# A change to a kernel

A Trainium2 kernel in raw Bass. Each change is traced through the code before it is run; then its result is given, and at the end why.

## The inputs

The reference program's inputs, by name, type and shape:

~~~text
x: float32 [8, 112, 256]
ctx_1024: float32 [8, 375, 256]
L0_attn_W_qk: float32 [256, 256]
L0_attn_W_v: float32 [256, 256]
L0_attn_alibi_slope: float32 [1]
L0_xattn_Wk: float32 [256, 256]
L0_xattn_Wv: float32 [256, 256]
L0_xattn_bv: float32 [256]
L0_xattn_Wq: float32 [256, 256]
L0_xattn_bq: float32 [256]
L0_xattn_Wo: float32 [256, 256]
L0_xattn_bo: float32 [256]
L0_ffn_gate_w: float32 [8, 256]
L0_ffn_gate_b: float32 [8]
L0_ffn_expert_bias: float32 [8]
L0_ffn_w1: float32 [8, 256, 1024]
L0_ffn_b1: float32 [8, 1024]
L0_ffn_w2: float32 [8, 1024, 256]
L0_ffn_b2: float32 [8, 256]
~~~

## The kernel

This version passes the check below. Parts that the changes do not touch are left out, as marked.

~~~python
from contextlib import ExitStack
import concourse.bass as bass
from concourse import mybir
F32 = mybir.dt.float32
BF16 = mybir.dt.bfloat16
F16 = mybir.dt.float16
I32 = mybir.dt.int32
U32 = mybir.dt.uint32
ALU = mybir.AluOpType
ACT = mybir.ActivationFunctionType
AX = mybir.AxisListType
P = 128
MASKED = -1.0e30
EPS = 1e-5
DROP = 4096
def decoder_layer(nc, x, ctx_in, w_qk, w_v, slope, wk, w_xv, bv, wq, bq, wo, bo,
                  gate_w, gate_b, expert_bias, w1, b1, w2, b2, out):
    B, S, D = x.shape
    SK = ctx_in.shape[1]
    E, _, F = w1.shape
    DC = D // P
    KC = 3
    SP_ = SK // KC
    FC = F // P
    FH = F // 2
    N = B * S
    TILES = -(-N // P)
    SLOTS = TILES + E - 1
    COLS = SLOTS + 2
    WE = 2 * DC * F
    BR = F + D
    SCALE = float(D) ** -0.5
    assert S <= P and SP_ * KC == SK and SP_ <= P and DC == 2 and FC * D == DC * F
    with ExitStack() as stack:
        def sb(name, shape, dt=F32):
            return stack.enter_context(nc.sbuf_tensor(name, shape, dt))
        def sem(name):
            return stack.enter_context(nc.semaphore(name))
        x2_rows = nc.dram_tensor("x2_rows", [N, D], F32, kind="Internal").ap()
        bias_parts = nc.dram_tensor("bias_parts", [3, E, BR], BF16, kind="Internal").ap()
        w_ex = sb("w_ex", [P, E * WE])
        bias_rows = sb("bias_rows", [P, E * BR], BF16)
        ident = sb("ident", [P, P])
        ones = sb("ones", [P, P])
# ... lines 45 to 49 left out
        wqk_s = sb("wqk_s", [P, DC, D])
        wvT = sb("wvT", [P, DC, D])
        a_x = sb("a_x", [P, DC, D])
        m_x = sb("m_x", [P, DC, D])
        c_x = sb("c_x", [P, DC])
        b_x = sb("b_x", [S, D])
        gwT = sb("gwT", [P, DC, E])
        gb = sb("gb", [S, E])
        shared = sb("shared", [P, 4480])
        raw = shared[:, 0:5 * DC * D].rearrange("p (n c d) -> p n c d", n=5, c=DC)
        raw_wv, raw_wo, raw_wq, raw_wk, raw_xv = (raw[:, n] for n in range(5))
        woT = shared[:, 2560:3072].rearrange("p (c d) -> p c d", c=DC)
        bst = shared[0:E, 3072:3072 + BR]
        gw_raw = sb("gw_raw", [E, D])
        gb_raw = sb("gb_raw", [S, 2, E])
        bq_col = sb("bq_col", [P, DC])
        bv_col = sb("bv_col", [P, DC])
        bv_wide = sb("bv_wide", [P, DC, S])
        bo_row = sb("bo_row", [1, D])
        slope_c = sb("slope_c", [S, 1])
        xw = [sb(f"xw{u}", [S, D]) for u in range(2)]
# ... lines 71 to 73 left out
        y1 = sb("y1", [S, D])
        x1 = sb("x1", [S, D])
        x1b = [sb(f"x1b{u}", [S, D]) for u in range(2)]
        x2 = sb("x2", [S, D])
        x2T = sb("x2T", [P, DC, S])
        cw_own = sb("cw_own", [SP_, KC, D])
        late = [(E - 1) * WE]
        def borrow(rows, *shape):
            n = shape[0] * (shape[1] if len(shape) == 2 else 1)
            v = w_ex[0:rows, late[0]:late[0] + n]
            late[0] += n
            assert late[0] <= E * WE
            return v.rearrange("p (a b) -> p a b", b=shape[1]) if len(shape) == 2 else v
        cw = [cw_own, borrow(SP_, KC, D)]
        xT = borrow(P, DC, S)
        gT = borrow(P, DC, S)
        uT = borrow(P, DC, S)
        x1T = borrow(P, DC, S)
# ... lines 92 to 97 left out
        st = sb("st", [P, 64])
        logit = sb("logit", [S, B, E])
        rt = sb("rt", [S, 2200])
        bpart = rt[0:E, 0:3 * BR // 2].bitcast(BF16).rearrange("p (n f) -> p n f", n=3)
# ... lines 102 to 119 left out
        bank = [stack.enter_context(nc.psum_tensor(f"bank{n}", [P, 512], F32)) for n in range(8)]
        def cols2(b, n=S):
            return bank[b][:, 0:DC * n].rearrange("p (c n) -> p c n", c=DC)
        names = """x_in0 x_in1 ctx_in0 ctx_in1 wqk_in wv_in weights_in small_in experts_in ident_ready ones_ready
            alibi_flat alibi_ready wide_ready tables_ready
            wvT_psum wvT_ready woT_psum woT_ready gwT_psum gwT_ready a_psum a_ready m_psum m_ready c_psum
            c_ready bx_psum bx_ready bias_split bias_stored bias_in bias_zeroed
# ... lines 127 to 133 left out
            hT0_psum hT1_psum hT0_ready hT1_ready y3_psum y3_ready y3_bn y3_agg y3_stats y3_rstd o_ready
            scattered0 scattered1 passed""".split()
        s = {n: sem(n) for n in names}
        x_in = [s["x_in0"], s["x_in1"]]
        c_in = [s["ctx_in0"], s["ctx_in1"]]
        gathered = [s["gathered0"], s["gathered1"]]
        scattered = [s["scattered0"], s["scattered1"]]
        idx_ready = [s["idx_ready0"], s["idx_ready1"]]
        oidx_ready = [s["oidx_ready0"], s["oidx_ready1"]]
        def wait(e, name, n):
            if not (isinstance(n, int) and n <= 0):
                e.wait_ge(s[name], n)
        def waited(e):
            e.sem_inc(s["passed"], 1)
        class Step:
            def __init__(self, t, u):
                self.t, self.u = t, u
                self.n = 2 * t + u
                self.a, self.b, self.c, self.d, self.g = (self.batch(k) for k in range(5))
            def batch(self, k):
                n = self.n - k
                return n if not isinstance(n, int) or 0 <= n < B else None
            def half(self, k):
                side = (self.u - k) % 2
                return side, self.t + (self.u - k - side) // 2
        STAGES = 5
        FULL = -(-(STAGES - 1) // 2)
        def run_steps(e, step, between=None):
            for n in range(2 * FULL):
                if between:
                    between(n)
                step(Step(n // 2, n % 2))
            with e.Fori(FULL, B // 2) as t:
                for u in range(2):
                    step(Step(t, u))
            for n in range(B, B + STAGES - 1):
                step(Step(n // 2, n % 2))
        block = stack.enter_context(nc.Block())
        @block.sync
        def _(sp):
            def load_x(k, step):
                side, before = step.half(k)
                if not (isinstance(before, int) and before == 0):
                    sp.wait_ge(s["y1_ready"], step.n - k - 1)
                sp.dma_start(xw[side][:, :], x[bass.ds(step.n - k, 1), :, :].rearrange("o s d -> (o s) d")).then_inc(x_in[side], 16)
            def load_ctx(k, step):
                side, before = step.half(k)
                if not (isinstance(before, int) and before == 0):
                    sp.wait_ge(s["ccT_psum"], step.n - k - 1)
                sp.dma_start(cw[side].rearrange("p c d -> p (c d)") if side else cw[side][:, :, :].rearrange("p c d -> p (c d)"),
                             ctx_in[bass.ds(step.n - k, 1), :, :].rearrange("o (p c) d -> (o p) (c d)", c=KC)).then_inc(c_in[side], 16)
            def load_weight(dst, src, name):
                sp.dma_start(dst, src.rearrange("(c p) e -> p c e", p=P)).then_inc(s[name], 16)
            def step(p):
                if p.g is not None:
                    sp.wait_ge(s["x2_ready"], p.g + 1)
                    sp.dma_start(x2_rows[bass.ds(p.g * S, S), :], x2[:, :]).then_inc(s["x2_stored"], 16)
                if p.batch(1) is not None and not (isinstance(p.n, int) and p.n < 3):
                    load_ctx(1, p)
                if p.batch(-1) is not None and not (isinstance(p.n, int) and p.n < 1):
                    load_x(-1, p)
            sp.sem_inc(s["x2_stored"], 16)
            load_x(0, Step(0, 0))
            load_weight(wqk_s[:, :, :], w_qk, "wqk_in")
            load_weight(raw_wv, w_v, "wv_in")
            load_x(0, Step(0, 1))
            for dst, src in ((raw_wo, wo), (raw_wq, wq), (raw_wk, wk), (raw_xv, w_xv)):
                load_weight(dst, src, "weights_in")
            load_ctx(0, Step(0, 0))
            load_ctx(0, Step(0, 1))
            for n in range(2 * FULL):
                step(Step(n // 2, n % 2))
            with sp.Fori(FULL, B // 2 - 1) as t:
                for u in range(2):
                    step(Step(t, u))
            for n in range(B - 2, B + STAGES - 1):
                step(Step(n // 2, n % 2))
        @block.gpsimd
        def _(pool):
            pool.memset(ident[:, :], 0.0).then_inc(s["ident_ready"], 1)
            pool.wait_ge(s["ident_ready"], 1)
            pool.affine_select(out=ident[:, :], in_=ident[:, :], compare_op=ALU.not_equal, fill=1.0, base=0,
                               pattern=[[-1, P]], channel_multiplier=1).then_inc(s["ident_ready"], 1)
            def rstd(n, k, rows):
                pool.wait_ge(s[f"y{n}_stats"], k + 1)
                pool.tensor_tensor(st[0:rows, 8 * n + 2:8 * n + 3], st[0:rows, 8 * n + 2:8 * n + 3], st[0:rows, 40:41],
                                   ALU.pow).then_inc(s[f"y{n}_rstd"], 1)
            def add_bias(p):
                side, before = p.half(2)
                pool.wait_ge(s["x1_ready"], p.c + 1)
                if not (isinstance(before, int) and before == 0):
                    pool.wait_ge(s["y2_ready"], p.c - 1)
                pool.wait_ge(s["bx_ready"], 1)
                pool.tensor_tensor(x1b[side][:, :], x1[:, :], b_x[:, :], ALU.add).then_inc(s["x1b_ready"], 1)
            pool.iota(iota_i[:, 0:P], pattern=[[1, P]], base=0, channel_multiplier=-1).then_inc(s["ones_ready"], 1)
            pool.iota(iota_i[:, P:2 * P], pattern=[[1, P]], base=0, channel_multiplier=0).then_inc(s["ones_ready"], 1)
            pool.iota(iota_i[:, 2 * P:2 * P + B], pattern=[[S, B]], base=0, channel_multiplier=1).then_inc(s["ones_ready"], 1)
            pool.memset(st[:, 40:41], -0.5).then_inc(s["ones_ready"], 1)
            pool.memset(ones[:, :], 1.0).then_inc(s["ones_ready"], 1)
            pool.memset(ones3[:, :], 0.0).then_inc(s["ident_ready"], 1)
            pool.memset(ones16[:, :], 1.0).then_inc(s["ones_ready"], 1)
            pool.wait_ge(s["ident_ready"], 3)
            pool.memset(ones3[0:3, :], 1.0).then_inc(s["ones_ready"], 1)
            pool.wait_ge(s["ones_ready"], 7)
            pool.affine_select(out=low16[:, :], in_=ones16[:, :], compare_op=ALU.is_gt, fill=0.0, base=0,
                               pattern=[[1, P]], channel_multiplier=-1).then_inc(s["ones_ready"], 1)
            pool.wait_ge(s["alibi_flat"], 1)
            pool.affine_select(out=alibi[:, :], in_=alibi[:, :], compare_op=ALU.is_ge, fill=MASKED, base=0,
                               pattern=[[-1, S]], channel_multiplier=1).then_inc(s["alibi_ready"], 1)
            pool.memset(bias_rows[:, :].bitcast(F32), 0.0).then_inc(s["bias_zeroed"], 1)
            pool.wait_ge(s["bias_split"], 1)
            pool.dma_start(bias_parts.rearrange("n e f -> e n f"), bpart[:, :, :]).then_inc(s["bias_stored"], 16)
            pool.wait_ge(s["bias_stored"], 16)
            pool.wait_ge(s["bias_zeroed"], 1)
            pool.dma_start(bias_rows[0:3, :], bias_parts.rearrange("n e f -> n (e f)")).then_inc(s["bias_in"], 16)
            def step(p):
                if p.c is not None:
                    rstd(1, p.c, S)
                if p.g is not None:
                    rstd(2, p.g, S)
                if p.c is not None:
                    add_bias(p)
            run_steps(pool, step)
            last_row = pool.to_reg(N - 1)
            def gather(u, k):
                pool.wait_ge(idx_ready[u], k + 1)
                waited(pool)
                pool.indirect_dma_start(xg[u], None, x2_rows, bass.IndirectOffsetOnAxis(ap=idx_in[u][:, :].bitcast(U32), axis=0),
                                        bounds_check=last_row, oob_is_err=False).then_inc(gathered[u], 16)
            def keep(u, k):
                pool.wait_ge(gathered[u], 16 * (k + 1))
                pool.wait_ge(s["y3_ready"], 2 * k + u + 1)
                waited(pool)
                pool.tensor_scalar(x_keep, xg[u], 1.0, 0.0, ALU.mult, ALU.add).then_inc(s["kept"], 1)
                pool.wait_ge(s["xgT_psum"], 2 * k + u + 1)
            pool.wait_ge(s["x2_stored"], 16 * (B + 1))
# ... lines 270 to 273 left out
            with pool.Fori(0, SLOTS // 2) as t:
                for u in range(2):
                    with pool.If(2 * t + u < used):
                        keep(u, t)
                        gather(u, t + 1)
                        pool.wait_ge(s["y3_stats"], 2 * t + u + 1)
                        pool.tensor_tensor(st[:, 26:27], st[:, 26:27], st[:, 40:41], ALU.pow).then_inc(s["y3_rstd"], 1)
                        pool.wait_ge(s["o_ready"], 2 * t + u + 1)
                        pool.wait_ge(oidx_ready[u], t + 1)
# ... lines 283 to 291 left out
        def _(act):
            def load_expert(e):
                act.dma_start(w_ex[:, bass.ds(e * WE, WE // 2)].rearrange("p (c f) -> p c f", c=DC),
                              w1[bass.ds(e, 1), :, :].rearrange("o (c p) f -> p (o c) f", p=P)).then_inc(s["experts_in"], 16)
                act.dma_start(w_ex[:, bass.ds(e * WE + WE // 2, WE // 2)].rearrange("p (c d) -> p c d", c=FC),
                              w2[bass.ds(e, 1), :, :].rearrange("o (c p) d -> p (o c) d", p=P)).then_inc(s["experts_in"], 16)
            def copy(dst, src, scale=1.0):
                return act.activation(dst, src, ACT.Copy, scale=scale)
            def step(p):
                if not isinstance(p.n, int) or 1 <= p.n < B:
                    load_expert(p.n - 1)
                if p.b is not None:
                    act.wait_ge(s["pT_psum"], p.b + 1)
                    copy(pT[:, :], bank[1][0:S, 0:S]).then_inc(s["pT_ready"], 1)
                if p.d is not None:
                    act.wait_ge(s["pcT_psum"], p.d + 1)
                    copy(pcT[:, :, :], bank[2][0:SP_, 0:KC * S].rearrange("p (c n) -> p c n", c=KC)).then_inc(s["pcT_ready"], 1)
                if p.b is not None:
                    act.wait_ge(s["uT_psum"], p.b + 1)
                    copy(uT[:, :, :], cols2(4)).then_inc(s["uT_ready"], 1)
                if p.a is not None:
                    act.wait_ge(s["xT_psum"], p.a + 1)
                    copy(xT[:, :, :], cols2(0)).then_inc(s["xT_ready"], 1)
                if p.d is not None:
                    act.wait_ge(s["ccT_psum"], p.d + 1)
                    copy(ccT[:, :, :], cols2(1)).then_inc(s["ccT_ready"], 1)
                if p.c is not None:
                    act.wait_ge(s["x1T_psum"], p.c + 1)
                    copy(x1T[:, :, :], cols2(3)).then_inc(s["x1T_ready"], 1)
                if p.a is not None:
                    act.wait_ge(s["gT_psum"], p.a + 1)
                    copy(gT[:, :, :], cols2(0), SCALE).then_inc(s["gT_ready"], 1)
                if p.g is not None:
                    act.wait_ge(s["x2T_psum"], p.g + 1)
                    copy(x2T[:, :, :], cols2(7)).then_inc(s["x2T_ready"], 1)
                if p.c is not None:
                    act.wait_ge(s["cT_psum"], p.c + 1)
                    copy(cT[:, 0, :], bank[5][:, 0:SK]).then_inc(s["cT_ready"], 1)
                    act.wait_ge(s["rT_psum"], p.c + 1)
                    act.wait_ge(s["c_ready"], 1)
                    for d in range(DC):
                        act.activation(rT[:, d, :], cols2(2)[:, d, :], ACT.Identity, bias=c_x[:, d:d + 1]).then_inc(s["rT_ready"], 1)
                if p.a is not None:
                    act.wait_ge(s["sc_max"], p.a + 1)
                    act.activation(pr[:, :], sc[:, :], ACT.Exp, bias=st[0:S, 0:1], accum_out=st[0:S, 1:2]).then_inc(s["p_ready"], 1)
                if p.c is not None:
                    act.wait_ge(s["sc2_max"], p.c + 1)
                    act.activation(pc[:, :], bank[5][0:S, 0:SK], ACT.Exp, bias=st[0:S, 2:3], accum_out=st[0:S, 3:4]).then_inc(s["pc_ready"], 1)
            def between(n):
                if n != 1:
                    return
                act.wait_ge(s["wvT_psum"], 1)
                copy(wvT[:, :, :], bank[4][:, :].rearrange("p (c d) -> p c d", c=DC)).then_inc(s["wvT_ready"], 1)
                act.wait_ge(s["woT_psum"], 1)
                copy(woT, bank[5][:, :].rearrange("p (c d) -> p c d", c=DC)).then_inc(s["woT_ready"], 1)
                act.wait_ge(s["a_psum"], 1)
                copy(a_x[:, :, :], bank[6][:, :].rearrange("p (c d) -> p c d", c=DC), SCALE).then_inc(s["a_ready"], 1)
                act.wait_ge(s["gwT_psum"], 1)
                copy(gwT[:, :, :], bank[2][:, 0:DC * E].rearrange("p (c d) -> p c d", c=DC)).then_inc(s["gwT_ready"], 1)
                act.wait_ge(s["m_psum"], 1)
                copy(m_x[:, :, :], bank[7][:, :].rearrange("p (c d) -> p c d", c=DC)).then_inc(s["m_ready"], 1)
                act.wait_ge(s["c_psum"], 1)
                copy(c_x[:, :], bank[5][:, 0:DC], SCALE).then_inc(s["c_ready"], 1)
                act.wait_ge(s["bx_psum"], 1)
                copy(b_x[:, :], bank[6][0:S, 0:D]).then_inc(s["bx_ready"], 1)
            for dst, src in ((gw_raw[:, :], gate_w), (bst[:, 0:F], b1), (bst[:, F:BR], b2),
                             (gb_raw[:, 0, :], gate_b.partition_broadcast(S)),
                             (gb_raw[:, 1, :], expert_bias.partition_broadcast(S)),
                             (slope_c[:, :], slope.partition_broadcast(S)),
                             (bo_row[:, :], bo.rearrange("(o d) -> o d", o=1)),
                             (bq_col[:, :], bq.rearrange("(c p) -> p c", p=P)),
                             (bv_col[:, :], bv.rearrange("(c p) -> p c", p=P))):
                act.dma_start(dst, src, allow_slow_non_contiguous=True).then_inc(s["small_in"], 16)
            run_steps(act, step, between)
            act.wait_ge(s["out2_psum"], B)
            act.wait_ge(s["x2_ready"], B)
            load_expert(E - 1)
            def xg_evacuated(n):
                act.wait_ge(s["xgT_psum"], n + 1)
                copy(xgT, cols2(6, P)).then_inc(s["xgT_ready"], 1)
            xg_evacuated(0)
            act.wait_ge(s["used_ready"], 1)
            used = act.value_load(slots_used[0:1, 0:1], min_val=TILES, max_val=SLOTS)
            with act.Fori(0, SLOTS // 2) as t:
                for u in range(2):
                    n = 2 * t + u
                    with act.If(n < used):
# ... lines 379 to 383 left out
                        act.wait_ge(s["hT1_psum"], n + 1)
                        copy(hidT[:, FC // 2:FC, :], bank[3][:, :].rearrange("p (c n) -> p c n", c=FC // 2)).then_inc(s["hT1_ready"], 1)
        @block.vector
        def _(dve):
            done = [0]
            def link(ins):
                done[0] += 1
                ins.then_inc(s["route"], 1)
                dve.wait_ge(s["route"], done[0])
            dve.wait_ge(s["ones_ready"], 8)
            dve.wait_ge(s["small_in"], 16 * 9)
            dve.tensor_copy(num[:, :], iota_i[0:S, P:2 * P])
            dve.tensor_copy(num16[:, :], iota_i[0:S, P:2 * P])
            link(dve.tensor_copy(sc[:, :], iota_i[0:S, 0:S]))
            dve.tensor_scalar(alibi[:, :], sc[:, :], slope_c[:, 0:1], None, ALU.mult).then_inc(s["alibi_flat"], 1)
            dve.tensor_tensor(gb[:, :], gb_raw[:, 0, :], gb_raw[:, 1, :], ALU.add).then_inc(s["logit_ready"], 1)
            dve.tensor_copy(bv_wide[:, :, :], bv_col[:, :].unsqueeze(2).to_broadcast([P, DC, S])).then_inc(s["wide_ready"], 1)
            def ln_mean(n, y, rows, k):
                part = st[0:rows, 38 + 6 * n:44 + 6 * n]
                dve.wait_ge(s[f"y{n}_ready"], k + 1 + (n == 3))
                dve.bn_stats(part, y).then_inc(s[f"y{n}_bn"], 1)
            def ln_merge(n, rows, k):
                part = st[0:rows, 38 + 6 * n:44 + 6 * n]
                dve.wait_ge(s[f"y{n}_bn"], k + 1)
                waited(dve)
                dve.bn_aggr(st[0:rows, 8 * n + 1:8 * n + 3], part).then_inc(s[f"y{n}_agg"], 1)
            def ln_var(n, rows, k):
                dve.wait_ge(s[f"y{n}_agg"], k + 1)
                dve.tensor_scalar(st[0:rows, 8 * n + 2:8 * n + 3], st[0:rows, 8 * n + 2:8 * n + 3], EPS, None,
                                  ALU.add).then_inc(s[f"y{n}_stats"], 1)
            def ln_apply(n, dst, y, rows, k):
                dve.wait_ge(s[f"y{n}_rstd"], k + 1)
                return dve.tensor_scalar(dst, y, st[0:rows, 8 * n + 1:8 * n + 2], st[0:rows, 8 * n + 2:8 * n + 3],
                                         ALU.subtract, ALU.mult)
            def step(p):
                if p.b is not None:
                    dve.wait_ge(s["p_ready"], p.b + 1)
                    dve.reciprocal(st[0:S, 4:5], st[0:S, 1:2]).then_inc(s["p_inv"], 1)
                if p.d is not None:
                    dve.wait_ge(s["pc_ready"], p.d + 1)
                    dve.reciprocal(st[0:S, 5:6], st[0:S, 3:4]).then_inc(s["pc_inv"], 1)
                if p.c is not None:
                    if not (isinstance(p.c, int) and p.c == 0):
                        dve.wait_ge(s["x1b_ready"], p.c)
                    ln_apply(1, x1[:, :], y1[:, :], S, p.c).then_inc(s["x1_ready"], 1)
                if p.g is not None:
                    dve.wait_ge(s["x2_stored"], 16 * p.g + 16)
                    ln_apply(2, x2[:, :], y2[:, :], S, p.g).then_inc(s["x2_ready"], 1)
                if p.c is not None:
                    dve.wait_ge(s["cT_psum"], p.c + 1)
                    dve.tensor_copy(cT[:, 1, :], bank[6][:, 0:SK]).then_inc(s["cT_ready"], 1)
                if p.a is not None:
                    dve.wait_ge(s["sc_psum"], p.a + 1)
                    dve.wait_ge(s["alibi_ready"], 1)
                    dve.tensor_tensor(sc[:, :], bank[3][0:S, 0:S], alibi[:, :], ALU.add).then_inc(s["sc_biased"], 1)
                    dve.wait_ge(s["sc_biased"], p.a + 1)
                    dve.tensor_reduce(st[0:S, 0:1], sc[:, :], AX.X, ALU.max, negate=True).then_inc(s["sc_max"], 1)
                if p.g is not None:
                    dve.wait_ge(s["gate_psum"], p.g + 1)
                    dve.wait_ge(s["logit_ready"], 1)
                    dve.tensor_tensor(logit[:, bass.ds(p.g, 1), :].rearrange("p o e -> p (o e)"), bank[7][0:S, 0:E],
                                      gb[:, :], ALU.add).then_inc(s["logit_ready"], 1)
                if p.c is not None:
                    dve.wait_ge(s["sc2_psum"], p.c + 1)
                    dve.tensor_reduce(st[0:S, 2:3], bank[5][0:S, 0:SK], AX.X, ALU.max, negate=True).then_inc(s["sc2_max"], 1)
                if p.b is not None:
                    dve.wait_ge(s["out1_psum"], p.b + 1)
                    dve.wait_ge(s["p_inv"], p.b + 1)
                    dve.scalar_tensor_tensor(y1[:, :], bank[4][0:S, 0:D], st[0:S, 4:5], xw[p.half(1)[0]][:, :],
                                             ALU.mult, ALU.add).then_inc(s["y1_ready"], 1)
                    ln_mean(1, y1[:, :], S, p.b)
                if p.d is not None:
                    dve.wait_ge(s["out2_psum"], p.d + 1)
                    dve.wait_ge(s["pc_inv"], p.d + 1)
                    dve.wait_ge(s["x1b_ready"], p.d + 1)
                    dve.scalar_tensor_tensor(y2[:, :], bank[6][0:S, 0:D], st[0:S, 5:6], x1b[p.half(3)[0]][:, :],
                                             ALU.mult, ALU.add).then_inc(s["y2_ready"], 1)
                if p.b is not None:
                    ln_merge(1, S, p.b)
                if p.d is not None:
                    ln_mean(2, y2[:, :], S, p.d)
                if p.b is not None:
                    ln_var(1, S, p.b)
                if p.d is not None:
                    ln_merge(2, S, p.d)
                    ln_var(2, S, p.d)
            def between(n):
                if n != 1:
                    return
                hi, mid, low = (bpart[:, n, :] for n in range(3))
                link(dve.tensor_copy(hi, bst))
                link(dve.tensor_tensor(bst, bst, hi, ALU.subtract))
                link(dve.tensor_copy(mid, bst))
                link(dve.tensor_tensor(bst, bst, mid, ALU.subtract))
                dve.tensor_copy(low, bst).then_inc(s["bias_split"], 1)
            run_steps(dve, step, between)
            at = [0]
            def room(*shape):
                n = 1
                for d in shape:
                    n *= d
                v = rt[:, at[0]:at[0] + n]
                at[0] += n
                if len(shape) == 2:
                    v = v.rearrange("p (a b) -> p a b", b=shape[1])
                if len(shape) == 3:
                    v = v.rearrange("p (a b c) -> p a b c", b=shape[1], c=shape[2])
                return v
            order = [0]
            def do(ins, *after):
                order[0] += 1
                ins.then_inc(s["route2"], 1)
                return order[0]
            def need(n):
                dve.wait_ge(s["route2"], n)
            def rows(v, n):
                return v.unsqueeze(1).to_broadcast([S, n, v.shape[-1]])
            def cols(v, n):
                return v.unsqueeze(2).to_broadcast([S, v.shape[-1], n])
# ... lines 503 to 607 left out
        def _(pe):
            def mm(dst, lhsT, rhs, k, last):
                return pe.matmul(dst, lhsT, rhs, start=(k == 0), stop=(k == last))
            def project(dst, weights, act_T):
                for e in range(DC):
                    for d in range(DC):
                        last = mm(dst[:, e, :], weights[:, d, e * P:(e + 1) * P], act_T[:, d, :], d, DC - 1)
                return last
            def flip(b, src, rows):
                for d in range(DC):
                    last = pe.transpose(cols2(b, rows)[:, d, :], src[:, d * P:(d + 1) * P], ident[0:rows, 0:rows])
                return last
            def flip_weights(b, src):
                dst = bank[b][:, :].rearrange("p (c d) -> p c d", c=DC)
                for d in range(DC):
                    for e in range(DC):
                        last = pe.transpose(dst[:, d, e * P:(e + 1) * P], src[:, e, d * P:(d + 1) * P], ident[:, :])
                return last
            def step(p):
                if p.b is not None:
                    pe.wait_ge(s["p_ready"], p.b + 1)
                    pe.transpose(bank[1][0:S, 0:S], pr[:, :], ident[0:S, 0:S]).then_inc(s["pT_psum"], 1)
                if p.d is not None:
                    pe.wait_ge(s["pc_ready"], p.d + 1)
# ... lines 632 to 634 left out
                if p.b is not None:
                    pe.wait_ge(s["pT_ready"], p.b + 1)
                    if not (isinstance(p.b, int) and p.b == 0):
                        pe.wait_ge(s["y1_ready"], p.b)
                    for d in range(DC):
                        last = mm(cols2(4)[:, d, :], xw[p.half(1)[0]][:, d * P:(d + 1) * P], pT[:, :], 0, 0)
                    last.then_inc(s["uT_psum"], 1)
                if p.a is not None:
                    side, before = p.half(0)
                    pe.wait_ge(x_in[side], 16 * (before + 1))
                    flip(0, xw[side], S).then_inc(s["xT_psum"], 1)
                if p.d is not None:
                    side, _ = p.half(3)
                    pe.wait_ge(s["pcT_ready"], p.d + 1)
# ... lines 649 to 652 left out
                if p.c is not None:
                    pe.wait_ge(s["x1_ready"], p.c + 1)
                    pe.wait_ge(s["sc_biased"], p.c + 2 if p.batch(1) is not None else B)
                    flip(3, x1, S).then_inc(s["x1T_psum"], 1)
                if p.a is not None:
                    pe.wait_ge(s["xT_ready"], p.a + 1)
                    pe.wait_ge(s["wqk_in"], 16)
                    project(cols2(0), wqk_s, xT).then_inc(s["gT_psum"], 1)
                if p.g is not None:
                    pe.wait_ge(s["x2_ready"], p.g + 1)
                    pe.wait_ge(s["logit_ready"], p.g + 1)
                    flip(7, x2, S).then_inc(s["x2T_psum"], 1)
                if p.c is not None:
                    side, before = p.half(2)
# ... lines 667 to 699 left out
                        last = mm(bank[6][0:S, 0:D], ccT[:, d, :], m_x[:, d, :], d, DC - 1)
                    last.then_inc(s["out2_psum"], 1)
            def between(n):
                if n != 1:
                    return
                pe.wait_ge(s["wv_in"], 16)
                flip_weights(4, raw_wv).then_inc(s["wvT_psum"], 1)
                pe.wait_ge(s["weights_in"], 16 * 4)
                flip_weights(5, raw_wo).then_inc(s["woT_psum"], 1)
                for d in range(DC):
                    for e in range(DC):
                        last = mm(bank[6][:, d * D:(d + 1) * D], raw_wq[:, e, d * P:(d + 1) * P], raw_wk[:, e, :], e, DC - 1)
                last.then_inc(s["a_psum"], 1)
                pe.wait_ge(s["small_in"], 16 * 9)
                for d in range(DC):
                    last = pe.transpose(bank[2][:, d * E:(d + 1) * E], gw_raw[:, d * P:(d + 1) * P], ident[0:E, 0:E])
                last.then_inc(s["gwT_psum"], 1)
                pe.wait_ge(s["woT_ready"], 1)
                for d in range(DC):
                    for e in range(DC):
                        last = mm(bank[7][:, d * D:(d + 1) * D], raw_xv[:, e, d * P:(d + 1) * P], woT[:, e, :], e, DC - 1)
                last.then_inc(s["m_psum"], 1)
                for d in range(DC):
                    for e in range(DC):
                        last = mm(bank[5][:, d:d + 1], raw_wk[:, e, d * P:(d + 1) * P], bq_col[:, e:e + 1], e, DC - 1)
                last.then_inc(s["c_psum"], 1)
                pe.wait_ge(s["a_ready"], 1)
                pe.wait_ge(s["wide_ready"], 1)
                pe.wait_ge(s["ones_ready"], 8)
                for e in range(DC):
                    mm(bank[6][0:S, 0:D], bv_wide[:, e, :], woT[:, e, :], e, DC)
                mm(bank[6][0:S, 0:D], ones[0:1, 0:S], bo_row[:, :], DC, DC).then_inc(s["bx_psum"], 1)
                for name in ("wvT_ready", "m_ready", "gwT_ready", "c_ready", "bx_ready"):
                    pe.wait_ge(s[name], 1)
            pe.wait_ge(s["ident_ready"], 3)
            run_steps(pe, step, between)
            pe.wait_ge(s["hot_ready"], 1)
# ... lines 737 to 748 left out
            def flip_rows(u, k):
                pe.wait_ge(gathered[u], 16 * (k + 1))
                flip(6, xg[u], P).then_inc(s["xgT_psum"], 1)
            flip_rows(0, 0)
            pe.wait_ge(s["used_ready"], 2)
# ... lines 754 to 782 left out
_INS = ["x", "ctx_1024", "L0_attn_W_qk", "L0_attn_W_v", "L0_attn_alibi_slope", "L0_xattn_Wk", "L0_xattn_Wv",
        "L0_xattn_bv", "L0_xattn_Wq", "L0_xattn_bq", "L0_xattn_Wo", "L0_xattn_bo", "L0_ffn_gate_w", "L0_ffn_gate_b",
        "L0_ffn_expert_bias", "L0_ffn_w1", "L0_ffn_b1", "L0_ffn_w2", "L0_ffn_b2"]
def kernel(**inputs):
# ... lines 787 to 791 left out
    for name in _INS:
        a = np.ascontiguousarray(inputs[name])
        arrays[f"in_{name}"] = a
        args.append(nc.dram_tensor(f"in_{name}", a.shape, mybir.dt.from_np(a.dtype), kind="ExternalInput").ap())
    out = nc.dram_tensor("out_0", inputs["x"].shape, F32, kind="ExternalOutput").ap()
# ... lines 797 to 800 left out
~~~

## The check

Each version is built for the chip and then run in the instruction-level simulator with its race detector on. The run must end, and the outputs must be finite and agree with the reference within bounds. A version can fail by a data race, a semaphore race, a deadlock, NaN or inf, wrong values, a read of memory that it has not written, or a refusal by the build. The simulator fills memory that was never written with NaN and refuses most reads of bytes that still belong to an earlier tile. The race detector takes semaphore waits and drains, with what follows from them, as order. Queue order serves between TensorE's matmuls and transposes, except in the row-tile case below; on another engine it does not order a compute instruction's write after an earlier compute instruction's read, whatever the distance. It also counts as data races, when nothing orders them, two engines on one PSUM bank and 32-partition quadrant, reads included; two matmuls from different row tiles of one tiling mode into one bank and quadrant; and two Pool instructions in which different Q7 cores both read or both write the same 16 partitions, the cores being counted from each operand's start partition. A wait on an engine's compute instruction covers its earlier compute instructions. Most reads of SBUF or PSUM bytes last written under another tensor's name are refused, padding included.

## Change 1, to the kernel above

~~~diff
--- before.py
+++ after.py
@@ -77,7 +77,8 @@
         x2 = sb("x2", [S, D])
         x2T = sb("x2T", [P, DC, S])
         cw_own = sb("cw_own", [SP_, KC, D])
-        late = [(E - 1) * WE]
+        LATE = 2
+        late = [(E - LATE) * WE]
         def borrow(rows, *shape):
             n = shape[0] * (shape[1] if len(shape) == 2 else 1)
             v = w_ex[0:rows, late[0]:late[0] + n]
@@ -85,6 +86,7 @@
             assert late[0] <= E * WE
             return v.rearrange("p (a b) -> p a b", b=shape[1]) if len(shape) == 2 else v
         cw = [cw_own, borrow(SP_, KC, D)]
+        x_all = borrow(S, B, D)
         xT = borrow(P, DC, S)
         gT = borrow(P, DC, S)
         uT = borrow(P, DC, S)
@@ -120,7 +122,8 @@
         bank = [stack.enter_context(nc.psum_tensor(f"bank{n}", [P, 512], F32)) for n in range(8)]
         def cols2(b, n=S):
             return bank[b][:, 0:DC * n].rearrange("p (c n) -> p c n", c=DC)
-        names = """x_in0 x_in1 ctx_in0 ctx_in1 wqk_in wv_in weights_in small_in experts_in ident_ready ones_ready
+        names = """x0_in x_in xw_ready ctx_in0 ctx_in1 wqk_in wv_in
+            slope_in a_in m_in gate_in bias_raw_in experts_in ident_ready ones_ready
             alibi_flat alibi_ready wide_ready tables_ready
             wvT_psum wvT_ready woT_psum woT_ready gwT_psum gwT_ready a_psum a_ready m_psum m_ready c_psum
             c_ready bx_psum bx_ready bias_split bias_stored bias_in bias_zeroed
@@ -134,7 +137,6 @@
             hT0_psum hT1_psum hT0_ready hT1_ready y3_psum y3_ready y3_bn y3_agg y3_stats y3_rstd o_ready
             scattered0 scattered1 passed""".split()
         s = {n: sem(n) for n in names}
-        x_in = [s["x_in0"], s["x_in1"]]
         c_in = [s["ctx_in0"], s["ctx_in1"]]
         gathered = [s["gathered0"], s["gathered1"]]
         scattered = [s["scattered0"], s["scattered1"]]
@@ -171,43 +173,43 @@
         block = stack.enter_context(nc.Block())
         @block.sync
         def _(sp):
-            def load_x(k, step):
-                side, before = step.half(k)
-                if not (isinstance(before, int) and before == 0):
-                    sp.wait_ge(s["y1_ready"], step.n - k - 1)
-                sp.dma_start(xw[side][:, :], x[bass.ds(step.n - k, 1), :, :].rearrange("o s d -> (o s) d")).then_inc(x_in[side], 16)
             def load_ctx(k, step):
                 side, before = step.half(k)
                 if not (isinstance(before, int) and before == 0):
                     sp.wait_ge(s["ccT_psum"], step.n - k - 1)
                 sp.dma_start(cw[side].rearrange("p c d -> p (c d)") if side else cw[side][:, :, :].rearrange("p c d -> p (c d)"),
                              ctx_in[bass.ds(step.n - k, 1), :, :].rearrange("o (p c) d -> (o p) (c d)", c=KC)).then_inc(c_in[side], 16)
-            def load_weight(dst, src, name):
-                sp.dma_start(dst, src.rearrange("(c p) e -> p c e", p=P)).then_inc(s[name], 16)
+            def load(name, dst, src):
+                sp.dma_start(dst, src, allow_slow_non_contiguous=True).then_inc(s[name], 16)
+            def load_weight(name, dst, src):
+                load(name, dst, src.rearrange("(c p) e -> p c e", p=P))
             def step(p):
                 if p.g is not None:
                     sp.wait_ge(s["x2_ready"], p.g + 1)
                     sp.dma_start(x2_rows[bass.ds(p.g * S, S), :], x2[:, :]).then_inc(s["x2_stored"], 16)
                 if p.batch(1) is not None and not (isinstance(p.n, int) and p.n < 3):
                     load_ctx(1, p)
-                if p.batch(-1) is not None and not (isinstance(p.n, int) and p.n < 1):
-                    load_x(-1, p)
             sp.sem_inc(s["x2_stored"], 16)
-            load_x(0, Step(0, 0))
-            load_weight(wqk_s[:, :, :], w_qk, "wqk_in")
-            load_weight(raw_wv, w_v, "wv_in")
-            load_x(0, Step(0, 1))
-            for dst, src in ((raw_wo, wo), (raw_wq, wq), (raw_wk, wk), (raw_xv, w_xv)):
-                load_weight(dst, src, "weights_in")
+            load("x0_in", x_all[:, 0, :], x[0])
+            load_weight("wqk_in", wqk_s[:, :, :], w_qk)
+            load("slope_in", slope_c[:, :], slope.partition_broadcast(S))
+            load("x_in", x_all[:, 1:B, :], x[1:B].rearrange("b s d -> s b d"))
+            load_weight("wv_in", raw_wv, w_v)
+            load_weight("a_in", raw_wq, wq)
+            load_weight("a_in", raw_wk, wk)
+            load("a_in", bq_col[:, :], bq.rearrange("(c p) -> p c", p=P))
             load_ctx(0, Step(0, 0))
+            load_weight("m_in", raw_wo, wo)
+            load_weight("m_in", raw_xv, w_xv)
+            load("m_in", bv_col[:, :], bv.rearrange("(c p) -> p c", p=P))
+            load("m_in", bo_row[:, :], bo.rearrange("(o d) -> o d", o=1))
             load_ctx(0, Step(0, 1))
-            for n in range(2 * FULL):
-                step(Step(n // 2, n % 2))
-            with sp.Fori(FULL, B // 2 - 1) as t:
-                for u in range(2):
-                    step(Step(t, u))
-            for n in range(B - 2, B + STAGES - 1):
-                step(Step(n // 2, n % 2))
+            load("gate_in", gw_raw[:, :], gate_w)
+            load("gate_in", gb_raw[:, 0, :], gate_b.partition_broadcast(S))
+            load("gate_in", gb_raw[:, 1, :], expert_bias.partition_broadcast(S))
+            load("bias_raw_in", bst[:, 0:F], b1)
+            load("bias_raw_in", bst[:, F:BR], b2)
+            run_steps(sp, step)
         @block.gpsimd
         def _(pool):
             pool.memset(ident[:, :], 0.0).then_inc(s["ident_ready"], 1)
@@ -246,7 +248,17 @@
             pool.wait_ge(s["bias_stored"], 16)
             pool.wait_ge(s["bias_zeroed"], 1)
             pool.dma_start(bias_rows[0:3, :], bias_parts.rearrange("n e f -> n (e f)")).then_inc(s["bias_in"], 16)
+            def copy_x(p):
+                side, _ = p.half(0)
+                if isinstance(p.a, int):
+                    pool.wait_ge(s["x_in" if p.a else "x0_in"], 16)
+                if not (isinstance(p.a, int) and p.a < 2):
+                    pool.wait_ge(s["uT_psum"], p.a - 1)
+                pool.tensor_tensor(xw[side][:, :], x_all[:, bass.ds(p.a, 1), :].rearrange("p o d -> p (o d)"),
+                                   ones[0:S, 0:1].to_broadcast([S, D]), ALU.mult).then_inc(s["xw_ready"], 1)
             def step(p):
+                if p.a is not None:
+                    copy_x(p)
                 if p.c is not None:
                     rstd(1, p.c, S)
                 if p.g is not None:
@@ -298,8 +310,8 @@
             def copy(dst, src, scale=1.0):
                 return act.activation(dst, src, ACT.Copy, scale=scale)
             def step(p):
-                if not isinstance(p.n, int) or 1 <= p.n < B:
-                    load_expert(p.n - 1)
+                if not isinstance(p.n, int) or LATE <= p.n < B:
+                    load_expert(p.n - LATE)
                 if p.b is not None:
                     act.wait_ge(s["pT_psum"], p.b + 1)
                     copy(pT[:, :], bank[1][0:S, 0:S]).then_inc(s["pT_ready"], 1)
@@ -338,34 +350,28 @@
                     act.wait_ge(s["sc2_max"], p.c + 1)
                     act.activation(pc[:, :], bank[5][0:S, 0:SK], ACT.Exp, bias=st[0:S, 2:3], accum_out=st[0:S, 3:4]).then_inc(s["pc_ready"], 1)
             def between(n):
-                if n != 1:
-                    return
-                act.wait_ge(s["wvT_psum"], 1)
-                copy(wvT[:, :, :], bank[4][:, :].rearrange("p (c d) -> p c d", c=DC)).then_inc(s["wvT_ready"], 1)
-                act.wait_ge(s["woT_psum"], 1)
-                copy(woT, bank[5][:, :].rearrange("p (c d) -> p c d", c=DC)).then_inc(s["woT_ready"], 1)
-                act.wait_ge(s["a_psum"], 1)
-                copy(a_x[:, :, :], bank[6][:, :].rearrange("p (c d) -> p c d", c=DC), SCALE).then_inc(s["a_ready"], 1)
-                act.wait_ge(s["gwT_psum"], 1)
-                copy(gwT[:, :, :], bank[2][:, 0:DC * E].rearrange("p (c d) -> p c d", c=DC)).then_inc(s["gwT_ready"], 1)
-                act.wait_ge(s["m_psum"], 1)
-                copy(m_x[:, :, :], bank[7][:, :].rearrange("p (c d) -> p c d", c=DC)).then_inc(s["m_ready"], 1)
-                act.wait_ge(s["c_psum"], 1)
-                copy(c_x[:, :], bank[5][:, 0:DC], SCALE).then_inc(s["c_ready"], 1)
-                act.wait_ge(s["bx_psum"], 1)
-                copy(b_x[:, :], bank[6][0:S, 0:D]).then_inc(s["bx_ready"], 1)
-            for dst, src in ((gw_raw[:, :], gate_w), (bst[:, 0:F], b1), (bst[:, F:BR], b2),
-                             (gb_raw[:, 0, :], gate_b.partition_broadcast(S)),
-                             (gb_raw[:, 1, :], expert_bias.partition_broadcast(S)),
-                             (slope_c[:, :], slope.partition_broadcast(S)),
-                             (bo_row[:, :], bo.rearrange("(o d) -> o d", o=1)),
-                             (bq_col[:, :], bq.rearrange("(c p) -> p c", p=P)),
-                             (bv_col[:, :], bv.rearrange("(c p) -> p c", p=P))):
-                act.dma_start(dst, src, allow_slow_non_contiguous=True).then_inc(s["small_in"], 16)
+                if n == 1:
+                    act.wait_ge(s["wvT_psum"], 1)
+                    copy(wvT[:, :, :], bank[4][:, :].rearrange("p (c d) -> p c d", c=DC)).then_inc(s["wvT_ready"], 1)
+                if n == 2:
+                    act.wait_ge(s["a_psum"], 1)
+                    copy(a_x[:, :, :], bank[6][:, :].rearrange("p (c d) -> p c d", c=DC), SCALE).then_inc(s["a_ready"], 1)
+                    act.wait_ge(s["c_psum"], 1)
+                    copy(c_x[:, :], bank[5][:, 0:DC], SCALE).then_inc(s["c_ready"], 1)
+                    act.wait_ge(s["woT_psum"], 1)
+                    copy(woT, bank[7][:, :].rearrange("p (c d) -> p c d", c=DC)).then_inc(s["woT_ready"], 1)
+                if n == 3:
+                    act.wait_ge(s["m_psum"], 1)
+                    copy(m_x[:, :, :], bank[6][:, :].rearrange("p (c d) -> p c d", c=DC)).then_inc(s["m_ready"], 1)
+                    act.wait_ge(s["gwT_psum"], 1)
+                    copy(gwT[:, :, :], bank[2][:, 0:DC * E].rearrange("p (c d) -> p c d", c=DC)).then_inc(s["gwT_ready"], 1)
+                    act.wait_ge(s["bx_psum"], 1)
+                    copy(b_x[:, :], bank[7][0:S, 0:D]).then_inc(s["bx_ready"], 1)
             run_steps(act, step, between)
             act.wait_ge(s["out2_psum"], B)
             act.wait_ge(s["x2_ready"], B)
-            load_expert(E - 1)
+            for e in range(E - LATE, E):
+                load_expert(e)
             def xg_evacuated(n):
                 act.wait_ge(s["xgT_psum"], n + 1)
                 copy(xgT, cols2(6, P)).then_inc(s["xgT_ready"], 1)
@@ -391,13 +397,11 @@
                 ins.then_inc(s["route"], 1)
                 dve.wait_ge(s["route"], done[0])
             dve.wait_ge(s["ones_ready"], 8)
-            dve.wait_ge(s["small_in"], 16 * 9)
+            dve.wait_ge(s["slope_in"], 16)
             dve.tensor_copy(num[:, :], iota_i[0:S, P:2 * P])
             dve.tensor_copy(num16[:, :], iota_i[0:S, P:2 * P])
             link(dve.tensor_copy(sc[:, :], iota_i[0:S, 0:S]))
             dve.tensor_scalar(alibi[:, :], sc[:, :], slope_c[:, 0:1], None, ALU.mult).then_inc(s["alibi_flat"], 1)
-            dve.tensor_tensor(gb[:, :], gb_raw[:, 0, :], gb_raw[:, 1, :], ALU.add).then_inc(s["logit_ready"], 1)
-            dve.tensor_copy(bv_wide[:, :, :], bv_col[:, :].unsqueeze(2).to_broadcast([P, DC, S])).then_inc(s["wide_ready"], 1)
             def ln_mean(n, y, rows, k):
                 part = st[0:rows, 38 + 6 * n:44 + 6 * n]
                 dve.wait_ge(s[f"y{n}_ready"], k + 1 + (n == 3))
@@ -449,7 +453,10 @@
                 if p.b is not None:
                     dve.wait_ge(s["out1_psum"], p.b + 1)
                     dve.wait_ge(s["p_inv"], p.b + 1)
-                    dve.scalar_tensor_tensor(y1[:, :], bank[4][0:S, 0:D], st[0:S, 4:5], xw[p.half(1)[0]][:, :],
+                    dve.wait_ge(s["x0_in"], 16)
+                    dve.wait_ge(s["x_in"], 16)
+                    dve.scalar_tensor_tensor(y1[:, :], bank[4][0:S, 0:D], st[0:S, 4:5],
+                                             x_all[:, bass.ds(p.b, 1), :].rearrange("p o d -> p (o d)"),
                                              ALU.mult, ALU.add).then_inc(s["y1_ready"], 1)
                     ln_mean(1, y1[:, :], S, p.b)
                 if p.d is not None:
@@ -468,8 +475,14 @@
                     ln_merge(2, S, p.d)
                     ln_var(2, S, p.d)
             def between(n):
-                if n != 1:
+                if n == 1:
+                    dve.wait_ge(s["m_in"], 16 * 4)
+                    dve.tensor_copy(bv_wide[:, :, :], bv_col[:, :].unsqueeze(2).to_broadcast([P, DC, S])).then_inc(s["wide_ready"], 1)
+                    dve.wait_ge(s["gate_in"], 16 * 3)
+                    dve.tensor_tensor(gb[:, :], gb_raw[:, 0, :], gb_raw[:, 1, :], ALU.add).then_inc(s["logit_ready"], 1)
+                if n != 2:
                     return
+                dve.wait_ge(s["bias_raw_in"], 16 * 2)
                 hi, mid, low = (bpart[:, n, :] for n in range(3))
                 link(dve.tensor_copy(hi, bst))
                 link(dve.tensor_tensor(bst, bst, hi, ALU.subtract))
@@ -640,9 +653,8 @@
                         last = mm(cols2(4)[:, d, :], xw[p.half(1)[0]][:, d * P:(d + 1) * P], pT[:, :], 0, 0)
                     last.then_inc(s["uT_psum"], 1)
                 if p.a is not None:
-                    side, before = p.half(0)
-                    pe.wait_ge(x_in[side], 16 * (before + 1))
-                    flip(0, xw[side], S).then_inc(s["xT_psum"], 1)
+                    pe.wait_ge(s["xw_ready"], p.a + 1)
+                    flip(0, xw[p.half(0)[0]], S).then_inc(s["xT_psum"], 1)
                 if p.d is not None:
                     side, _ = p.half(3)
                     pe.wait_ge(s["pcT_ready"], p.d + 1)
@@ -700,37 +712,41 @@
                         last = mm(bank[6][0:S, 0:D], ccT[:, d, :], m_x[:, d, :], d, DC - 1)
                     last.then_inc(s["out2_psum"], 1)
             def between(n):
-                if n != 1:
-                    return
-                pe.wait_ge(s["wv_in"], 16)
-                flip_weights(4, raw_wv).then_inc(s["wvT_psum"], 1)
-                pe.wait_ge(s["weights_in"], 16 * 4)
-                flip_weights(5, raw_wo).then_inc(s["woT_psum"], 1)
-                for d in range(DC):
+                if n == 1:
+                    pe.wait_ge(s["wv_in"], 16)
+                    flip_weights(4, raw_wv).then_inc(s["wvT_psum"], 1)
+                    pe.wait_ge(s["wvT_ready"], 1)
+                if n == 2:
+                    pe.wait_ge(s["a_in"], 16 * 3)
+                    for d in range(DC):
+                        for e in range(DC):
+                            last = mm(bank[6][:, d * D:(d + 1) * D], raw_wq[:, e, d * P:(d + 1) * P], raw_wk[:, e, :], e, DC - 1)
+                    last.then_inc(s["a_psum"], 1)
+                    for d in range(DC):
+                        for e in range(DC):
+                            last = mm(bank[5][:, d:d + 1], raw_wk[:, e, d * P:(d + 1) * P], bq_col[:, e:e + 1], e, DC - 1)
+                    last.then_inc(s["c_psum"], 1)
+                    pe.wait_ge(s["m_in"], 16 * 4)
+                    flip_weights(7, raw_wo).then_inc(s["woT_psum"], 1)
+                    pe.wait_ge(s["a_ready"], 1)
+                    pe.wait_ge(s["c_ready"], 1)
+                if n == 3:
+                    pe.wait_ge(s["woT_ready"], 1)
+                    for d in range(DC):
+                        for e in range(DC):
+                            last = mm(bank[6][:, d * D:(d + 1) * D], raw_xv[:, e, d * P:(d + 1) * P], woT[:, e, :], e, DC - 1)
+                    last.then_inc(s["m_psum"], 1)
+                    pe.wait_ge(s["gate_in"], 16 * 3)
+                    for d in range(DC):
+                        last = pe.transpose(bank[2][:, d * E:(d + 1) * E], gw_raw[:, d * P:(d + 1) * P], ident[0:E, 0:E])
+                    last.then_inc(s["gwT_psum"], 1)
+                    pe.wait_ge(s["wide_ready"], 1)
+                    pe.wait_ge(s["ones_ready"], 8)
                     for e in range(DC):
-                        last = mm(bank[6][:, d * D:(d + 1) * D], raw_wq[:, e, d * P:(d + 1) * P], raw_wk[:, e, :], e, DC - 1)
-                last.then_inc(s["a_psum"], 1)
-                pe.wait_ge(s["small_in"], 16 * 9)
-                for d in range(DC):
-                    last = pe.transpose(bank[2][:, d * E:(d + 1) * E], gw_raw[:, d * P:(d + 1) * P], ident[0:E, 0:E])
-                last.then_inc(s["gwT_psum"], 1)
-                pe.wait_ge(s["woT_ready"], 1)
-                for d in range(DC):
-                    for e in range(DC):
-                        last = mm(bank[7][:, d * D:(d + 1) * D], raw_xv[:, e, d * P:(d + 1) * P], woT[:, e, :], e, DC - 1)
-                last.then_inc(s["m_psum"], 1)
-                for d in range(DC):
-                    for e in range(DC):
-                        last = mm(bank[5][:, d:d + 1], raw_wk[:, e, d * P:(d + 1) * P], bq_col[:, e:e + 1], e, DC - 1)
-                last.then_inc(s["c_psum"], 1)
-                pe.wait_ge(s["a_ready"], 1)
-                pe.wait_ge(s["wide_ready"], 1)
-                pe.wait_ge(s["ones_ready"], 8)
-                for e in range(DC):
-                    mm(bank[6][0:S, 0:D], bv_wide[:, e, :], woT[:, e, :], e, DC)
-                mm(bank[6][0:S, 0:D], ones[0:1, 0:S], bo_row[:, :], DC, DC).then_inc(s["bx_psum"], 1)
-                for name in ("wvT_ready", "m_ready", "gwT_ready", "c_ready", "bx_ready"):
-                    pe.wait_ge(s[name], 1)
+                        mm(bank[7][0:S, 0:D], bv_wide[:, e, :], woT[:, e, :], e, DC)
+                    mm(bank[7][0:S, 0:D], ones[0:1, 0:S], bo_row[:, :], DC, DC).then_inc(s["bx_psum"], 1)
+                    for name in ("m_ready", "gwT_ready", "bx_ready"):
+                        pe.wait_ge(s[name], 1)
             pe.wait_ge(s["ident_ready"], 3)
             run_steps(pe, step, between)
             pe.wait_ge(s["hot_ready"], 1)
~~~

### Trace

1. The hunks, in order.
- (a) `LATE = 2` starts the borrowed area in `w_ex` one expert earlier.
- (b) `x_all = borrow(S, B, D)` is new.
- (c) Semaphores: `x_in0`, `x_in1`, `weights_in`, `small_in` go; `x0_in`, `x_in`, `xw_ready`, `slope_in`, `a_in`, `m_in`, `gate_in`, `bias_raw_in` come.
- (d) SP: loads regrouped; x goes to `x_all` in two DMAs; `run_steps(sp, step)` replaces the loops.
- (e) Pool: `copy_x` copies `x_all` into `xw[side]` at the head of each step.
- (f) ACT: expert loads shift by `LATE`; `between` spreads over n = 1, 2, 3 (banks 4, 6, 5, 7, 2); the small loads leave.
- (g) DVE: waits on `slope_in`, reads `x_all` for y1, and its `between` is split: `bv_wide` and `gb` at n = 1, the bias split at n = 2.
- (h) PE: flips `xw` on `xw_ready`; its `between` spreads over n = 1, 2, 3.

2. Space and expert order (a, b, f). `hidT[:, FC // 2:FC, :]` fills a 512-column bank with 128 columns per chunk, so FC = 8, F = 1024, and with D = 256, WE = 4096. Expert loads formerly covered 0..B-2 and then E-1, so the passing code implies B = E. The new loop gives n = 2..B-1, experts 0..B-3, then E-2 and E-1: complete, in the same order. `x_all` needs B * 256 columns of the 4096 added (2048 for B = 8), and `borrow` asserts the bound. Both late experts are loaded behind `out2_psum >= B` and `x2_ready >= B`. The y1 reads of `x_all` precede the last x2 on DVE, and the Pool copies lead to out2 through `xw_ready`. Space and reuse hold.

3. DMA counts (c, d). `a_in` gets wq, wk, bq: 48, awaited as `16 * 3`. `m_in` gets wo, xv, bv, bo: 64, awaited as `16 * 4`. `gate_in` gets 48 and `bias_raw_in` gets 32, each awaited in full. `x0_in` and `x_in` carry one DMA each. The Trainium skill's DMA page says that only the full count shows that shared in-flight transfers have landed; every wait here asks for the full count. No partial wait appears.

4. New operand on Pool (e). `pool.tensor_tensor(xw[side][:, :], x_all[...], ones[0:S, 0:1].to_broadcast([S, D]), ALU.mult)` has SBUF operands only, starting at partition 0, so each core keeps its own partitions. Is `ones` ordered? Increments of `ones_ready` by Pool before the low16 select are three iotas, `st`, `ones`, `ones16`, `ones3`: seven, and Pool waits for 7 before the steps. That read is covered.

5. Reuse of `xw` (e). Batch a overwrites batch a-2's side. The readers of a-2 on PE are the flip and the uT matmuls; the wait is `uT_psum >= p.a - 1`, which is the count after batch a-2. For a = 2 that is 1, met in PE step 1. DVE no longer reads `xw`. The write is ordered.

6. Where does Pool reach its first `copy_x`? Pool's printed stream before `run_steps(pool, step)` is, in order: ident, iotas, memsets and the low16 select (with waits on Pool's own `ident_ready` and `ones_ready`), `wait_ge(alibi_flat, 1)`, the alibi select, the `bias_rows` memset, then
`pool.wait_ge(s["bias_split"], 1)`,
the store to `bias_parts`, `wait_ge(bias_stored, 16)`, `wait_ge(bias_zeroed, 1)`, the load of `bias_rows`, and only then the steps. The diff's hunk shows `bias_stored`, `bias_zeroed` and the `bias_rows` DMA as context directly above `copy_x`, and no hunk removes or moves the `bias_split` wait. So copy 0 follows `bias_split >= 1` on Pool's single instruction stream.

7. Who gives `bias_split`? `dve.tensor_copy(low, bst).then_inc(s["bias_split"], 1)`, in DVE's `between`, now past `if n != 2: return`. `run_steps` calls `between(n)` and then `step(n)`, so DVE must complete its program through step 0, `between(1)` and step 1 first.

8. DVE by hand. The preamble waits `ones_ready >= 8` and `slope_in >= 16`; both arrive, and `alibi_flat` becomes 1, which lets Pool go on to its `bias_split` wait. `between(0)` does nothing. Step 0 has a = 0 and b, c, d, g None, so its first wait is `dve.wait_ge(s["sc_psum"], p.a + 1)`, that is 1.

9. Can `sc_psum` reach 1? The increment belongs to PE, in the lines left out (667 to 699), but PE step 0 begins, with b None, at `pe.wait_ge(s["xw_ready"], p.a + 1)`, that is 1, before the flip that gives `xT_psum`. PE's stream cannot pass it. ACT step 0 likewise stands at `xT_psum >= 1`.

10. Does anything else raise `xw_ready`? The only increment is in `copy_x` on Pool, a semaphore new in this diff, so left-out lines carry no other. The cycle is then closed: Pool waits for `bias_split` from DVE `between(2)`; DVE waits in step 0 for `sc_psum`; PE waits in step 0 for `xw_ready`; `xw_ready` comes from Pool after the first wait. Before the change PE's flip waited on a load's `x_in[side]`, and Pool's first step work was at c = 0, n = 2, after DVE's `between(1)`, so the same Pool wait was harmless. Even the old position n = 1 for the split would not free the new arrangement, since DVE step 0 precedes it.

11. Remaining places (f, h). `bx_ready` moves to `between(3)`, while Pool's `add_bias` at n = 2 waits on it. PE step 2 needs only `copy_x(2)` and `rstd`, which stand earlier in Pool's step, and `x1b_ready` is first needed by DVE at n = 3. So that delay makes no cycle of its own. Bank 7 is rewritten for bx after `woT_ready`, and bank 6 for m after `a_ready`: each write waits for its evacuation.

12. Weighing. Before the stall only loads, Pool constants, the alibi work and DVE's preamble run, and their accesses are ordered by `ones_ready`, `slope_in`, `route`, `alibi_flat` and `ident_ready`; no earlier race is found. The operands look legal to the build. The stall depends on no timing: it arises on every schedule at batch 0. The forecast is a deadlock among Pool, DVE, PE and ACT, with Pool held at `bias_split`.

Verdict before the run: it deadlocks (chance of passing: 2 in 100).

### Result

The version deadlocked.

~~~text
DeadlockException: Deadlock detected!
simulate(): machine quiescent with 21 timeline(s) still parked — deadlock:
  core 0 I-1193: parked on SemWait { wait: SyncWait { sync_type: semaphore, id: 102, ant_name: Some("xw_ready"), wait_mode: sem_ge_imm, wait_value: Some(1), wait_reg: None }, receive_overhead_ns: 29 }
  core 0 I-153: parked on SemWait { wait: SyncWait { sync_type: semaphore, id: 133, ant_name: Some("bias_split"), wait_mode: sem_ge_imm, wait_value: Some(1), wait_reg: None }, receive_overhead_ns: 8 }
  core 0 I-357: parked on SemWait { wait: SyncWait { sync_type: semaphore, id: 137, ant_name: Some("xT_psum"), wait_mode: sem_ge_imm, wait_value: Some(1), wait_reg: None }, receive_overhead_ns: 8 }
[cut]
~~~

## Trying a fix

Steps 6 to 10 found it: I-1193 is PE at `xw_ready` 1, I-153 Pool at `bias_split` 1, I-357 ACT at `xT_psum` 1; the message is cut before DVE. Pool's bias wait must follow its copies 0 and 1; n = 2 also keeps it before `rstd`.

~~~diff
--- before.py
+++ after.py
@@ -244,9 +244,12 @@
                                pattern=[[-1, S]], channel_multiplier=1).then_inc(s["alibi_ready"], 1)
             pool.memset(bias_rows[:, :].bitcast(F32), 0.0).then_inc(s["bias_zeroed"], 1)
-            pool.wait_ge(s["bias_split"], 1)
-            pool.dma_start(bias_parts.rearrange("n e f -> e n f"), bpart[:, :, :]).then_inc(s["bias_stored"], 16)
-            pool.wait_ge(s["bias_stored"], 16)
-            pool.wait_ge(s["bias_zeroed"], 1)
-            pool.dma_start(bias_rows[0:3, :], bias_parts.rearrange("n e f -> n (e f)")).then_inc(s["bias_in"], 16)
+            def between(n):
+                if n != 2:
+                    return
+                pool.wait_ge(s["bias_split"], 1)
+                pool.dma_start(bias_parts.rearrange("n e f -> e n f"), bpart[:, :, :]).then_inc(s["bias_stored"], 16)
+                pool.wait_ge(s["bias_stored"], 16)
+                pool.wait_ge(s["bias_zeroed"], 1)
+                pool.dma_start(bias_rows[0:3, :], bias_parts.rearrange("n e f -> n (e f)")).then_inc(s["bias_in"], 16)
             def copy_x(p):
                 side, _ = p.half(0)
@@ -266,5 +269,5 @@
                 if p.c is not None:
                     add_bias(p)
-            run_steps(pool, step)
+            run_steps(pool, step, between)
             last_row = pool.to_reg(N - 1)
             def gather(u, k):
~~~

Pool now makes copies 0 and 1 first, so PE, ACT and DVE can finish steps 0 and 1, and DVE's `between(2)` gives `bias_split` without needing copy 2. The bias DMAs still precede every `rstd` and `add_bias`, as before the change, and no count moves. The remaining risk is a fault the deadlock hid, such as bank 6, 2 or 7 reuse in PE's `between(3)`, whose neighbours are left out. A pass is likely. Chance of passing: 80 in 100.

The patched version passed the check.

The run confirms that the deadlock is gone and that no hidden fault shows in the check; the patched version was not run on a chip. The patch cures the fault: Pool's copies 0 and 1 now precede the bias wait. Copy 2, and with it PE's third flip, still stands behind `bias_split` and `bias_stored`. By the printed code, placing the block at n == 3 would put copy 2 ahead of them.

## Why change 1 failed

The deciding rule comes from the code and the overview of the Trainium skill: each engine has one instruction stream, and a wait holds what follows it. Before the change no engine needed work from Pool's steps until n = 2, so the bias wait ahead of them was harmless.

A chip would hang too (not run): unsatisfiable semaphore waits are a listed hang cause.

The trace in hindsight. The trace reached the cause; steps 6 to 10 decided it, and they hold. Recounts hold: `a_in` 48, `m_in` 64, `gate_in` 48, `bias_raw_in` 32, seven Pool increments of `ones_ready` before the low16 select. Step 2's B = E was inferred from the passing loads. Step 9 rested on left-out PE lines for `sc_psum`; the parked `xw_ready` and `xT_psum` waits bear out the part of the chain before it. The printed lines close the cycle even without `sc_psum`: DVE step 1, which comes before `between(2)`, waits for `p_ready` 1, and ACT gives that only after its `xT_psum` wait. Step 11's finding, that `add_bias` at n = 2 may wait for `bx_ready` from n = 3 without a cycle, is borne out by the patched version, which keeps that order and passes. For bank 6, step 11 names the wrong wait: between `a_ready` and the m matmuls, DVE still copies cT out of bank 6 in step 2, and PE's wait for that copy would be in left-out lines; the patched version's pass is the only evidence shown for it.

To carry over. When a change makes an engine a producer in the first loop trip, list every wait that engine meets before the instruction that produces, and check that none depends, directly or through other engines, on work that stands behind a wait for that product.
